# A change to a kernel

A Trainium2 kernel in Tile for eight cores. Each change is traced through the code before it is run; then its result is given, and at the end why.

## The reference

~~~python
import numpy as np
import jax
import jax.numpy as jnp
def _softmax(x, axis=-1):
    return jax.nn.softmax(x, axis=axis)
def _gelu(x):
    return jax.nn.gelu(x, approximate=True)
def _silu(x):
    return jax.nn.silu(x)
def _sigmoid(x):
    return jax.nn.sigmoid(x)
def _layernorm(x, axis=-1, eps=1e-5):
    m = jnp.mean(x, axis=axis, keepdims=True)
    v = jnp.var(x, axis=axis, keepdims=True)
    return (x - m) / jnp.sqrt(v + eps)
def _scatter_add(tgt, idx, src, axis=0):
    return tgt.at[idx].add(src)
def _segment_sum(src, seg, n):
    return jax.ops.segment_sum(src, seg, n)
kernel_name = 'mk_rec_standalone_d1_rec_5a0562'
def setup_float32(seed: int = 0):
    np.random.seed(seed)
    _w = jnp.asarray
    def _rec_inputs():
        import jax
        import jax.numpy as jnp
        _rk = jax.random.key(0)
        r_x = -0.000520686 + 1.00062 * jax.random.normal(jax.random.fold_in(_rk, 1), (1024, 64, 16), jnp.float32)
        return r_x
    r_x = _rec_inputs()
    def _L0_rec_setup():
        import jax, jax.numpy as jnp
        import numpy as np
        B, F, E = (2048, 64, 16)
        CROSS = [128, 128, 128]
        def _cin_forward(x, Ws, bs, fc_w, fc_b, split_half=True):
            x0 = x
            h = x
            xs = []
            n = len(Ws)
            for i in range(n):
                z = jnp.einsum('bfe,bge->bfge', x0, h)
                Bn, f0, fh, e = z.shape
                z = z.reshape(Bn, f0 * fh, e)
                y = jnp.einsum('oc,bce->boe', Ws[i], z) + bs[i][None, :, None]
                if split_half and i != n - 1:
                    half = y.shape[1] // 2
                    x_i, h = (y[:, :half, :], y[:, half:, :])
                else:
                    x_i, h = (y, y)
                xs.append(x_i)
            pooled = jnp.sum(jnp.concatenate(xs, axis=1), axis=2)
            return pooled @ fc_w.T + fc_b
        key = jax.random.key(0)
        ks = jax.random.split(key, 16)
        x = jax.random.normal(ks[0], (B, F, E), dtype=jnp.float32)
        prev = F
        ws, bs = ([], [])
        fc_in = 0
        for i, out_ch in enumerate(CROSS):
            in_ch = F * prev
            s = 1.0 / np.sqrt(in_ch)
            ws.append(jax.random.uniform(ks[1 + 2 * i], (out_ch, in_ch), jnp.float32, -s, s))
            bs.append(jax.random.uniform(ks[2 + 2 * i], (out_ch,), jnp.float32, -s, s))
            if i != len(CROSS) - 1:
                out_ch //= 2
            prev = out_ch
            fc_in += prev
        sfc = 1.0 / np.sqrt(fc_in)
        fc_w = jax.random.uniform(ks[10], (1, fc_in), jnp.float32, -sfc, sfc)
        fc_b = jax.random.uniform(ks[11], (1,), jnp.float32, -sfc, sfc)
        return {'x': x, 'W0': ws[0], 'b0': bs[0], 'W1': ws[1], 'b1': bs[1], 'W2': ws[2], 'b2': bs[2], 'fc_w': fc_w, 'fc_b': fc_b}
    _L0_rec_all = _L0_rec_setup()
    _L0_rec_in = {k: v for k, v in _L0_rec_all.items() if k in ('W0', 'b0', 'W1', 'b1', 'W2', 'b2', 'fc_w', 'fc_b', )}
    del _L0_rec_all
    return {
        "r_x": r_x,
        "L0_rec_W0": _L0_rec_in["W0"],
        "L0_rec_b0": _L0_rec_in["b0"],
        "L0_rec_W1": _L0_rec_in["W1"],
        "L0_rec_b1": _L0_rec_in["b1"],
        "L0_rec_W2": _L0_rec_in["W2"],
        "L0_rec_b2": _L0_rec_in["b2"],
        "L0_rec_fc_w": _L0_rec_in["fc_w"],
        "L0_rec_fc_b": _L0_rec_in["fc_b"],
    }
def reference_float32(r_x, L0_rec_W0, L0_rec_b0, L0_rec_W1, L0_rec_b1, L0_rec_W2, L0_rec_b2, L0_rec_fc_w, L0_rec_fc_b):
    import jax
    import jax.numpy as jnp
    def _L0_rec_ref(x, W0, b0, W1, b1, W2, b2, fc_w, fc_b):
        import jax, jax.numpy as jnp
        import numpy as np
        B, F, E = (2048, 64, 16)
        CROSS = [128, 128, 128]
        def _cin_forward(x, Ws, bs, fc_w, fc_b, split_half=True):
            x0 = x
            h = x
            xs = []
            n = len(Ws)
            for i in range(n):
                z = jnp.einsum('bfe,bge->bfge', x0, h)
                Bn, f0, fh, e = z.shape
                z = z.reshape(Bn, f0 * fh, e)
                y = jnp.einsum('oc,bce->boe', Ws[i], z) + bs[i][None, :, None]
                if split_half and i != n - 1:
                    half = y.shape[1] // 2
                    x_i, h = (y[:, :half, :], y[:, half:, :])
                else:
                    x_i, h = (y, y)
                xs.append(x_i)
            pooled = jnp.sum(jnp.concatenate(xs, axis=1), axis=2)
            return pooled @ fc_w.T + fc_b
        return _cin_forward(x, [W0, W1, W2], [b0, b1, b2], fc_w, fc_b)
    y = _L0_rec_ref(r_x, L0_rec_W0, L0_rec_b0, L0_rec_W1, L0_rec_b1, L0_rec_W2, L0_rec_b2, L0_rec_fc_w, L0_rec_fc_b)
    return y
def setup_inputs():
    return {k: jnp.asarray(v).astype(jnp.bfloat16) for k, v in setup_float32(0).items()}
def reference(**inputs):
    out = reference_float32(**{k: v.astype(jnp.float32) for k, v in inputs.items()})
    return jax.tree.map(lambda v: v.astype(jnp.bfloat16), out)
~~~

## The kernel

This version passes the check below.

~~~python
import numpy as np
import ml_dtypes
import concourse.bass as bass
from concourse import mybir
BF = mybir.dt.bfloat16
F32 = mybir.dt.float32
AF = mybir.ActivationFunctionType
ALU = mybir.AluOpType
CORES = ("core_a", "core_b", "hbm")
ALL = [list(range(8))]
BANKS = ((0, 3), (3, 6), (6, 9), (9, 12), (12, 14), (14, 16))
AT = [(i, e - lo) for i, (lo, hi) in enumerate(BANKS) for e in range(lo, hi)]
def input_shard_spec():
    return {"r_x": (CORES, None, None), "L0_rec_W0": (None, CORES), "L0_rec_W1": (None, CORES), "L0_rec_W2": (None, CORES)}
def kernel(tc, ins, outs):
    nc = tc.nc
    x, W0d, W1d, W2d = ins["r_x"], ins["L0_rec_W0"], ins["L0_rec_W1"], ins["L0_rec_W2"]
    b0d, b1d, b2d = ins["L0_rec_b0"], ins["L0_rec_b1"], ins["L0_rec_b2"]
    fcw, fcb = ins["L0_rec_fc_w"], ins["L0_rec_fc_b"]
    cst_d = nc.inline_tensor(np.eye(128, dtype=np.float32).astype(ml_dtypes.bfloat16), "consts")
    pv_ = nc.vector.partition_id()
    pa_ = nc.scalar.partition_id()
    def col(d):
        return d.rearrange("(p a) -> p a", a=1)
    with tc.sbuf_pool(name="s", bufs=1) as pool, tc.psum_pool(name="acc", bufs=1) as pacc, \
            tc.psum_pool(name="ring", bufs=2) as ring, tc.manual_schedule():
        VC, AC = nc.vector.tensor_copy, nc.scalar.copy
        warm = pool.tile([128, 512], BF, name="warm")
        nc.vector.memset(warm[:], 0.0)
        scrap = pool.tile([1, 8], BF, name="scrap")
        AC(scrap[:], warm[0:1, 0:8])
        fcs = pool.tile([128, 4], BF, name="fcs")
        fc0, fc2 = fcs[0:64, 0:1], fcs[:, 2:3]
        ones = pool.tile([128, 128], BF, name="ones")
        nc.gpsimd.memset(fcs[64:128, 0:2], 0.0)
        nc.gpsimd.memset(fcs[:, 3:4], 1.0 / 16.0)
        W2 = pool.tile([128, 8, 64], BF, name="W2")
        xt = pool.tile([128, 131, 16], BF, name="xt")
        xg = pool.tile([128, 128, 16], BF, name="xg")
        ident = pool.tile([128, 128], BF, name="ident")
        identf = pool.tile([128, 128], F32, name="identf")
        W1 = pool.tile([128, 8, 64], BF, name="W1")
        An = pool.tile([64, 8, 128], BF, name="An")
        W0t = pool.tile([64, 8, 64], BF, name="W0t")
        bP = pool.tile([128, 4], BF, name="bP")
        nc.gpsimd.memset(bP[:, 3:4], 0.0)
        KR = pool.tile([128, 2, 65], BF, name="KR")
        W = pool.tile([128, 2, 17, 65], BF, name="W")
        z = [pool.tile([128, 2048], BF, name=f"z{c}") for c in range(17)]
        HS = pool.tile([128, 16, 65], F32, name="HS")
        V2 = pool.tile([128, 128], BF, name="V2")
        LA = pool.tile([64, 8, 128], BF, name="LA")
        LT = pool.tile([65, 8, 128], BF, name="LT")
        sm = pool.tile([65, 3, 8], BF, name="sm")
        D = pool.tile([128, 4, 64], BF, name="D")
        every = pool.tile([1, 8, 128], BF, name="every")
        WAg = W[:, 0, 0:16, 0:64]
        WTg = W[:, 1, 0:16, :]
        nc.scalar.dma_start(out=ident[:], in_=cst_d[:, :])
        nc.scalar.dma_start(out=An[:, :, 0:64], in_=W0d[64:128, :].rearrange("p (a b) -> p a b", b=64))
        nc.sync.dma_start(out=xt[:, 0:64, :], in_=x[:, :, :])
        nc.sync.dma_start(out=fc2, in_=col(fcw[0, 128:256]))
        nc.sync.dma_start(out=W2[:].rearrange("p a b -> p (a b)"), in_=W2d[:, :])
        nc.sync.dma_start(out=fc0, in_=col(fcw[0, 0:64]))
        nc.sync.dma_start(out=W0t[:].rearrange("p a b -> p (a b)"), in_=W0d[0:64, :])
        nc.sync.dma_start(out=W1[:].rearrange("p a b -> p (a b)"), in_=W1d[:, :])
        nc.gpsimd.memset(KR[:], 0.0)
        nc.gpsimd.memset(ones[:], 1.0)
        nc.sync.dma_start(out=fcs[0:64, 1:2], in_=col(fcw[0, 64:128]))
        nc.gpsimd.memset(sm[:], 0.0)
        pads = {n: pool.tile([128, 2, 2, 64], BF, name=n) for n in ("SA", "ST")}
        for n in pads:
            nc.gpsimd.memset(pads[n][64:128], 0.0)
        nc.gpsimd.memset(D[:], 0.0)
        nc.gpsimd.memset(V2[0:64, :], 0.0)
        nc.gpsimd.memset(W[:, 0, :, 64:65], 0.0)
        nc.gpsimd.memset(W[64:128, 0, 16, 0:64], 0.0)
        nc.gpsimd.memset(HS[:, :, 64:65], 1.0)
        nc.gpsimd.memset(z[15][96:128, :].bitcast(F32), 1.0019378662109375)
        def heat(n, m=512):
            pw = ring.tile([128, 512], F32, name="r")
            for _ in range(n):
                nc.tensor.matmul(pw[:, 0:m], lhsT=warm[:, 0:128], rhs=warm[:, 0:m], start=True, stop=True, skip_group_check=True)
        def trp(ps, src, b, h, e0, e1):
            for e in range(e0, e1):
                nc.tensor.transpose(ps[:, e, :], src[:, b:b + 128, 8 * h + e], ident[:])
        def trh(src, b, h, slot):
            ps = pacc.tile([128, 8, 128], BF, name=f"H{slot}")
            trp(ps, src, b, h, 0, 8)
            return ps[:].rearrange("p a b -> p (a b)")
        G = {k: pool.tile([128, 2048], BF, name=f"g{k}") for k in (1, 2, 3, 4)}
        B = {b: pool.tile([128, 2048], BF, name=f"b{b}") for b in (0, 1, 2, 3)}
        XX = B[0]
        def chunk(k, b):
            return 4 * k - 1 - b
        def prod(k, b, eng=None, c0=0, c1=2048):
            n = 96 if (k, b) == (4, 0) else 128
            (eng or nc.vector).tensor_tensor(out=z[chunk(k, b)][0:n, c0:c1], in0=G[k][0:n, c0:c1],
                                             in1=B[b][0:n, c0:c1], op=ALU.mult)
        def after(a, b):
            tc.add_manual_dep(a.ins, b.ins.name, mybir.DependencyInfo(mybir.DependencyClass.Sync, mybir.DependencyReason.DATA),
                              reason="transfer order")
        def shift(t, top, bot, c0=0, c1=2048):
            a = nc.sync.dma_start(out=t[0:64, c0:c1], in_=XX[top:top + 64, c0:c1])
            nc.sync.dma_start(out=t[64:128, c0:c1], in_=XX[bot:bot + 64, c0:c1])
            return a
        def at(t, off, dims):
            f = t.rearrange("p a b -> p (a b)")[:, bass.ds(off, 1)]
            return bass.AP(f.tensor, f.offset, [list(f.ap[0])] + dims)
        r8 = pv_ * 8
        k4 = (pv_ // 2) * 4 + 4
        b3 = 3 - (pv_ % 2) * 2
        r8a = pa_ * 8
        early = pool.tile([1, 8, 128], BF, name="early")
        for o in (r8 + 1, r8 + 63, r8, k4, b3):
            nc.vector.memset(at(early[:], o, [[1, 1]]), 0.0)
        for o in (r8a, r8a + 5, r8a + 67, r8a + 4):
            AC(at(early[:], o, [[1, 1]]), warm[0:1, 0:1])
        def pack(pk, src, j0, n, o, reg, cp):
            st = 1 if o else -1
            cp(pk[:, :, :, o, j0:j0 + n], at(src, reg + j0 + (1 if o else 63), [[st, 16], [16 * st, 2], [129, n]]))
        def swap(L, pk, sem):
            v = pk[:].rearrange("p (s a) h o j -> p s (a h o) j", s=8)
            for i in range(2):
                cc.remote_dma_broadcast_einops(L[:, :, 64 * i:64 * i + 64].rearrange("p q (r j) -> p q r j", j=8), v,
                                               remote_sem=sem, rearrange="R p S q j -> S p q R j")
            cc.wait_inc(sem, 32, acquire=[L[:]])
        def both(L, m, name):
            S = pads[name]
            return S, nc.vector.tensor_tensor(out=S[0:m], in0=at(L[:], k4, [[512, 2], [272, 2], [1, 64]]),
                                              in1=at(L[:], b3 + 128, [[511, 2], [256, 2], [1, 64]]), op=ALU.add)
        def turn(S, m):
            pw = ring.tile([128, 2, m], F32, name="r")
            for j in range(2):
                nc.tensor.matmul(pw[:, j, :], lhsT=S[:, j].rearrange("p h f -> p (h f)"), rhs=ident[:, 0:m], start=True,
                                 stop=True, skip_group_check=True)
            return pw
        def turned(pw, m, name, cp):
            t = pool.tile([128, 2, m], BF, name=name)
            return t, cp(t[:], pw[:])
        cm = tc.collective(replica_groups=ALL, shared_outs=[V2[64:128, :], LA[:], LT[:], D[0:65, 0:3], WAg, WTg, every[:]], sems=7)
        cc = cm.__enter__()
        s_v2, s_la, s_lt, s_d, s_a, s_w, s_o = cc.sems
        def gather(out, src, sem):
            cc.remote_dma_broadcast_einops(out, src, remote_sem=sem, repeat="R p f -> S p R f")
        def spread(out, src, sem):
            cc.remote_dma_broadcast_einops(out.rearrange("p (r j) g -> p r j g", j=2), src, remote_sem=sem,
                                           repeat="R p j g -> S p R j g")
            cc.wait_inc(sem, 16, acquire=[out])
        heat(6)
        heat(1, 160)
        VC(xt[:, 64:128, :], xt[:, 0:64, :])
        VC(xt[:, 128:131, :], xt[:, 0:3, :])
        VC(xg[:, 0:64, :], xt[:, 4:68, :])
        AC(xg[:, 64:128, :], xt[:, 20:84, :])
        nc.gpsimd.tensor_copy(identf[:], ident[:])
        pv = ring.tile([128, 8], F32, name="r")
        for j in range(8):
            nc.tensor.matmul(pv[64:128, j:j + 1], lhsT=W2[:, j, :], rhs=fc2, start=True, stop=True,
                             skip_group_check=True)
        x0 = pacc.tile([128, 8, 128], BF, name="H0")
        trp(x0, xt, 0, 0, 0, 8)
        v2m = pool.tile([128, 8], BF, name="v2m")
        VC(v2m[64:128, :], pv[64:128, :])
        for i in range(2):
            gather(V2[64:128, 64 * i:64 * i + 64].rearrange("p (r f) -> p r f", f=8), v2m[64:128, :], s_v2)
        cc.wait_inc(s_v2, 32, acquire=[V2[64:128, :]])
        for i, bd in enumerate((b0d, b1d, b2d)):
            nc.sync.dma_start(out=bP[:, i:i + 1], in_=col(bd[:]))
        nc.sync.dma_start(out=bP[0:1, 3:4], in_=col(fcb[:]))
        nc.sync.dma_start(out=KR[96:97, 0, 0:64], in_=b0d[64:128].rearrange("(a p) -> a p", a=1))
        VC(An[:, :, 64:128], An[:, :, 0:64])
        pkA = pool.tile([64, 16, 2, 2, 8], BF, name="pkA")
        for o in range(2):
            pack(pkA, An[:], 0, 8, o, r8, VC)
        swap(LA, pkA, s_la)
        VC(XX[:, 0:1024], x0[:].rearrange("p a b -> p (a b)"))
        shift(G[2], 8, 24, 0, 1024)
        pkT = pool.tile([65, 16, 2, 2, 8], BF, name="pkT")
        pts = [pacc.tile([65, 4, 128], F32, name=f"H{4 + i}") for i in range(2)]
        for i in range(2):
            for h in range(2):
                nc.tensor.matmul(pts[i][64:65, :, 64 * h:64 * h + 64], lhsT=fc0, rhs=W0t[:, 4 * i:4 * i + 4, :],
                                 start=True, stop=True, skip_group_check=True)
        for i in range(2):
            for j in range(4):
                nc.tensor.matmul(pts[i][0:64, j, :], lhsT=W1[:, 4 * i + j, :], rhs=V2[:], start=True,
                                 stop=True, skip_group_check=True)
        x1 = trh(xt, 0, 1, 1)
        g1a = trh(xg, 0, 0, 2)
        for o in range(2):
            pack(pkT, pts[0][:], 0, 4, o, r8, VC)
        for o in range(2):
            pack(pkT, pts[1][:], 4, 4, o, r8a, AC)
        swap(LT, pkT, s_lt)
        for i in range(2):
            AC(sm[:, 0, 4 * i:4 * i + 4], at(pts[i][:], r8a + 4 * i, [[129, 4]]))
        AC(XX[:, 1024:2048], x1)
        SA, _ = both(LA, 64, "SA")
        tm = turn(SA, 64)
        am, _ = turned(tm, 64, "am", VC)
        VC(sm[0:64, 2, :], at(An[:], r8, [[129, 8]]))
        cs = pool.tile([128, 1], BF, name="cs")
        cj = pool.tile([128, 4], F32, name="cj")
        with nc.allow_low_precision("the constant is used in bf16"):
            nc.vector.tensor_tensor_reduce(out=cj[:], in0=fcs[:], in1=bP[:], scale=1.0, scalar=0.0, op0=ALU.mult, op1=ALU.add,
                                           accum_out=cs[:])
        spread(WAg, am[:], s_a)
        g1b = trh(xg, 0, 1, 3)
        pv1 = ring.tile([128, 4], F32, name="r")
        for j in range(4):
            nc.tensor.matmul(pv1[:, j:j + 1], lhsT=W1[:, 2 * j:2 * j + 2, :].rearrange("p a b -> p (a b)"), rhs=fcs[:, 1:2],
                             start=True, stop=True, skip_group_check=True)
        VC(G[1][:, 0:512], g1a[:, 0:512])
        AC(G[1][:, 1024:2048], g1b)
        ST, st_i = both(LT, 65, "ST")
        tm = turn(ST, 65)
        b1a = trh(xt, 1, 0, 4)
        VC(G[1][:, 512:1024], g1a[:, 512:1024])
        tmine, _ = turned(tm, 65, "tmine", VC)
        spread(WTg, tmine[:], s_w)
        for j in range(2):
            VC(sm[0:64, 1, j::2], pv1[64 * j:64 * j + 64, :])
        prod(1, 0, c1=512)
        cc.remote_dma_broadcast_einops(D[0:65, 0:3].rearrange("p t (r j) -> p t r j", j=8), sm[:], remote_sem=s_d,
                                       repeat="R p t j -> S p t R j")
        cc.wait_inc(s_d, 16, acquire=[D[0:65, 0:3]])
        prod(1, 0, c0=512, c1=1024)
        b1b = trh(xt, 1, 1, 5)
        nc.gpsimd.tensor_copy(z[16][64:128, :], XX[64:128, :])
        prod(1, 0, c0=1024)
        AC(B[1][:, 0:1024], b1a)
        AC(B[1][:, 1024:2048], b1b)
        after(shift(G[2], 8, 24, 1024, 2048), st_i)
        shift(G[3], 12, 28)
        shift(G[4], 16, 32)
        shift(B[2], 2, 2)
        shift(B[3], 3, 3)
        nc.scalar.activation(z[16][0:64, :], XX[0:64, :], AF.Square)
        prod(2, 0, c1=1024)
        prod(1, 1, c1=1024)
        prod(1, 1, c0=1024)
        prod(2, 0, c0=1024)
        prod(2, 1, c1=1024)
        prod(2, 1, nc.gpsimd, c0=1024)
        H = [pacc.tile([128, 3, 130], F32, name=f"H{i}") for i in range(6)]
        def mm(c, e, lo, hi, start, stop):
            o = H[AT[e][0]][:, AT[e][1], :]
            o, w = ((o[:, 0:64], W[:, 0, c, 0:64]) if hi == 64 else (o[:, 65:130], W[:, 1, c, :]) if lo == 64 else
                    (o.rearrange("p (a b) -> p a b", a=2), W[:, :, c, :]))
            nc.tensor.matmul(o, lhsT=z[c][:, 128 * e:128 * e + 128], rhs=w, start=start, stop=stop, skip_group_check=True)
        def form(c, lo, hi, first=False, e0=0, e1=16):
            for e in range(e0, e1):
                mm(c, e, lo, hi, first and AT[e][1] == 0, False)
        form(chunk(1, 0), 0, 64, first=True, e1=8)
        pu = ring.tile([128, 2], F32, name="r")
        nc.tensor.matmul(pu[:, 0:1], lhsT=V2[:], rhs=bP[:, 1:2], start=True, stop=True, skip_group_check=True)
        nc.tensor.matmul(pu[:, 1:2], lhsT=ones[:], rhs=cs[:], start=True, stop=True, skip_group_check=True)
        form(chunk(1, 0), 0, 64, first=True, e0=8, e1=12)
        AC(KR[96:97, 1, 64:65], pu[96:97, 1:2])
        AC(W[96:128, :, 15, :], KR[96:128])
        prod(3, 0, nc.gpsimd)
        form(chunk(1, 0), 64, 129, e1=12)
        pw = ring.tile([128, 2, 65], F32, name="r")
        nc.tensor.matmul(pw[:, 1, :], lhsT=D[:, 0:2, :].rearrange("p t f -> p (t f)"), rhs=ident[:, 0:65], start=True,
                         stop=True, skip_group_check=True)
        nc.tensor.matmul(pw[:, 0, :], lhsT=D[:, 2:4, :].rearrange("p t f -> p (t f)"), rhs=ident[:, 0:65], start=True, stop=True, skip_group_check=True)
        AC(W[:, :, 16, :], pw[:])
        AC(W[64:128, 1, 16, 64:65], pu[64:128, 0:1])
        form(chunk(2, 0), 0, 129, e1=8)
        form(chunk(1, 1), 0, 129, e1=8)
        form(chunk(1, 0), 0, 129, first=True, e0=12)
        form(chunk(1, 1), 0, 129, e0=8)
        form(chunk(2, 0), 0, 129, e0=8)
        form(chunk(2, 1), 0, 129, e1=8)
        form(16, 0, 129)
        form(chunk(2, 1), 0, 129, e0=8)
        plan = [(3, 1, 0), (4, 0, 0), (4, 1, 0), (1, 2, 0), (2, 2, 1), (3, 2, 0), (4, 2, 0), (1, 3, 0), (2, 3, 0),
                (3, 3, 2), (4, 3, 3)]
        for k, b, eng in plan:
            if eng == 2:
                prod(k, b, nc.gpsimd, c0=1024)
                prod(k, b, c1=1024)
            elif eng == 3:
                prod(k, b, c1=1024)
                prod(k, b, c0=1024)
            else:
                prod(k, b, nc.gpsimd if eng else None)
        for k, b in ((3, 1), (4, 0), (4, 1), (3, 0), (1, 2), (3, 2), (4, 2), (2, 2)):
            form(chunk(k, b), 0, 129)
        LAST = [chunk(1, 3), chunk(2, 3), chunk(3, 3), chunk(4, 3)]
        acc = pool.tile([128, 4], F32, name="accs")
        junk = pool.tile([128, 4], F32, name="junk")
        part = pool.tile([128, 1], F32, name="part")
        tot = [pool.tile([128, 1], BF, name=f"tot{i}") for i in range(2)]
        pr = ring.tile([1, 128], F32, name="r")
        for i, (e0, e1) in enumerate(BANKS):
            for c in LAST:
                for e in range(e0, e1):
                    mm(c, e, 0, 64, False, False)
            AC(HS[:, e0:e1, 0:64], H[i][:, 0:e1 - e0, 0:64])
        for i, (e0, e1) in enumerate(BANKS):
            for c in LAST:
                for e in range(e0, e1):
                    mm(c, e, 64, 129, False, c == LAST[-1])
            scr = pool.tile([128, 3, 65], F32, name=f"scr{i}")
            with nc.allow_low_precision("the output is bf16"):
                nc.vector.tensor_tensor_reduce(out=scr[:, 0:e1 - e0, :], in0=HS[:, e0:e1, :], in1=H[i][:, 0:e1 - e0, 65:130],
                                               scale=1.0, scalar=0.0, op0=ALU.mult, op1=ALU.add,
                                               accum_out=acc[:, i:i + 1] if i < 4 else tot[i - 4][:])
        nc.scalar.activation(junk[:], acc[:], AF.Copy, accum_out=part[:])
        nc.tensor.matmul(pr[:], lhsT=part[:], rhs=identf[:], start=True, stop=False)
        for i in range(2):
            nc.tensor.matmul(pr[:], lhsT=tot[i][:], rhs=ident[:], start=False, stop=i == 1)
        mine = pool.tile([1, 128], BF, name="mine")
        AC(mine[:], pr[:])
        gather(every[:], mine[:], s_o)
        cc.wait_inc(s_o, 16, acquire=[every[:]])
        cm.__exit__(None, None, None)
        nc.sync.dma_start(out=outs[0][:, :].rearrange("(o n) c -> o (n c)", o=1), in_=every[:].rearrange("p a b -> p (a b)"))
~~~

## The check

Each version is built for the chip and then run in the instruction-level simulator with its race detector on. The run must end, and the outputs must be finite and agree with the reference within bounds. A version can fail by a data race, a semaphore race, a deadlock, NaN or inf, wrong values, a read of memory that it has not written, or a refusal by the build. The simulator fills memory that was never written with NaN and refuses most reads of bytes that still belong to an earlier tile. Tile gives a tile its slot at its first write; tiles of one tag take their slots in the order in which the code first writes them, while other ready work may be reordered; a deadlock over slots is found when the kernel is built. The race detector takes semaphore waits and drains, with what follows from them, as order. Queue order serves between TensorE's matmuls and transposes, except in the row-tile case below; on another engine it does not order a compute instruction's write after an earlier compute instruction's read, whatever the distance. It also counts as data races, when nothing orders them, two engines on one PSUM bank and 32-partition quadrant, reads included; two matmuls from different row tiles of one tiling mode into one bank and quadrant; and two Pool instructions in which different Q7 cores both read or both write the same 16 partitions, the cores being counted from each operand's start partition. A wait on an engine's compute instruction covers its earlier compute instructions. Most reads of SBUF or PSUM bytes last written under another tensor's name are refused, padding included.

## Change 1, to the kernel above

~~~diff
--- before.py
+++ after.py
@@ -198,13 +198,13 @@
         AC(XX[:, 1024:2048], x1)
         SA, _ = both(LA, 64, "SA")
         tm = turn(SA, 64)
-        am, _ = turned(tm, 64, "am", VC)
         VC(sm[0:64, 2, :], at(An[:], r8, [[129, 8]]))
         cs = pool.tile([128, 1], BF, name="cs")
         cj = pool.tile([128, 4], F32, name="cj")
         with nc.allow_low_precision("the constant is used in bf16"):
             nc.vector.tensor_tensor_reduce(out=cj[:], in0=fcs[:], in1=bP[:], scale=1.0, scalar=0.0, op0=ALU.mult, op1=ALU.add,
                                            accum_out=cs[:])
+        am, _ = turned(tm, 64, "am", VC)
         spread(WAg, am[:], s_a)
         g1b = trh(xg, 0, 1, 3)
         pv1 = ring.tile([128, 4], F32, name="r")
@@ -213,23 +213,25 @@
                              start=True, stop=True, skip_group_check=True)
         VC(G[1][:, 0:512], g1a[:, 0:512])
         AC(G[1][:, 1024:2048], g1b)
+        b1a = pacc.tile([128, 8, 128], BF, name="H4")
+        trp(b1a, xt, 1, 0, 0, 4)
         ST, st_i = both(LT, 65, "ST")
         tm = turn(ST, 65)
-        b1a = trh(xt, 1, 0, 4)
+        trp(b1a, xt, 1, 0, 4, 8)
         VC(G[1][:, 512:1024], g1a[:, 512:1024])
         tmine, _ = turned(tm, 65, "tmine", VC)
         spread(WTg, tmine[:], s_w)
-        for j in range(2):
-            VC(sm[0:64, 1, j::2], pv1[64 * j:64 * j + 64, :])
         prod(1, 0, c1=512)
         cc.remote_dma_broadcast_einops(D[0:65, 0:3].rearrange("p t (r j) -> p t r j", j=8), sm[:], remote_sem=s_d,
                                        repeat="R p t j -> S p t R j")
         cc.wait_inc(s_d, 16, acquire=[D[0:65, 0:3]])
         prod(1, 0, c0=512, c1=1024)
+        for j in range(2):
+            VC(sm[0:64, 1, j::2], pv1[64 * j:64 * j + 64, :])
         b1b = trh(xt, 1, 1, 5)
         nc.gpsimd.tensor_copy(z[16][64:128, :], XX[64:128, :])
         prod(1, 0, c0=1024)
-        AC(B[1][:, 0:1024], b1a)
+        AC(B[1][:, 0:1024], b1a[:].rearrange("p a b -> p (a b)"))
         AC(B[1][:, 1024:2048], b1b)
         after(shift(G[2], 8, 24, 1024, 2048), st_i)
         shift(G[3], 12, 28)
@@ -256,20 +258,20 @@
         pu = ring.tile([128, 2], F32, name="r")
         nc.tensor.matmul(pu[:, 0:1], lhsT=V2[:], rhs=bP[:, 1:2], start=True, stop=True, skip_group_check=True)
         nc.tensor.matmul(pu[:, 1:2], lhsT=ones[:], rhs=cs[:], start=True, stop=True, skip_group_check=True)
-        form(chunk(1, 0), 0, 64, first=True, e0=8, e1=12)
         AC(KR[96:97, 1, 64:65], pu[96:97, 1:2])
         AC(W[96:128, :, 15, :], KR[96:128])
         prod(3, 0, nc.gpsimd)
-        form(chunk(1, 0), 64, 129, e1=12)
+        form(chunk(1, 0), 64, 129, e1=8)
+        form(chunk(1, 0), 0, 129, first=True, e0=8, e1=14)
+        form(chunk(2, 0), 0, 129, e1=8)
         pw = ring.tile([128, 2, 65], F32, name="r")
         nc.tensor.matmul(pw[:, 1, :], lhsT=D[:, 0:2, :].rearrange("p t f -> p (t f)"), rhs=ident[:, 0:65], start=True,
                          stop=True, skip_group_check=True)
         nc.tensor.matmul(pw[:, 0, :], lhsT=D[:, 2:4, :].rearrange("p t f -> p (t f)"), rhs=ident[:, 0:65], start=True, stop=True, skip_group_check=True)
         AC(W[:, :, 16, :], pw[:])
         AC(W[64:128, 1, 16, 64:65], pu[64:128, 0:1])
-        form(chunk(2, 0), 0, 129, e1=8)
         form(chunk(1, 1), 0, 129, e1=8)
-        form(chunk(1, 0), 0, 129, first=True, e0=12)
+        form(chunk(1, 0), 0, 129, first=True, e0=14)
         form(chunk(1, 1), 0, 129, e0=8)
         form(chunk(2, 0), 0, 129, e0=8)
         form(chunk(2, 1), 0, 129, e1=8)
~~~

### Trace

1. The hunks in order.
 - Hunk 1: the copy of `tm` into `am` moves behind the `An` copy and the `cs` reduction on VectorE. It touches tag "r", `sm` row 2, `cs` and semaphore s_a.
 - Hunk 2a: `b1a` becomes an explicit H4 tile, with transposes e 0-3 before `turn(ST, 65)` and 4-7 after. `AC(B[1]...)` takes the rearranged view.
 - Hunk 2b: the two copies of `pv1` into `sm[0:64, 1, j::2]` move below the broadcast of `sm`, its wait on s_d, and a `prod`.
 - Hunk 3: chunk 3's matmuls on e 8-13 become one pass over columns 0-129. Chunk 7's e 0-7 pass moves before `pw`, and the last first-pass starts at e0=14.

2. Does delaying `am` create a cycle? The reduction needs `fcs` and `bP`. The `bP` loads are issued on the sync queue after `cc.wait_inc(s_v2, 32...)`, and depend on neither `am` nor s_a. The `An` copy needs only `An`. So `am` merely comes later, still before `spread(WAg, am[:], s_a)`. No cycle forms.

3. Are ring slots still safe? First writes of tag "r" run: two heats, `pv`, SA's `tm`, `pv1`, ST's `tm`, `pu`, `pw`. With two slots, ST's `tm` takes SA's slot, freed by `am`, which is earlier in the code. `pu` takes ST's slot, freed by `tmine`, which precedes `pu`. `pw` takes `pv1`'s slot, freed by the moved `sm` copies, which still precede `pw`. All releases come earlier than the reuse.

4. Does the split `b1a` hit live data? H4 last held `pts[0]`, read by the VC packs and by `AC(sm[:, 0, 0:4], ...)`. Both precede the new tile's first write. Eight by 128 bf16 is 2048 bytes, one bank. These bf16 transposes do not accumulate, and the two halves are disjoint, so the bits cleared between them cost nothing. The only reader is the AC into `B[1][:, 0:1024]`, after both halves; its rearranged view is [128, 1024], matching the destination.

5. Are the accumulation flags right in hunk 3? `start` is `AT[e][1] == 0`, true at e = 0, 3, 6, 9, 12, 14.
 - The first form, e 0-7, columns 0-64, starts H0, H1 and H2. The 64-129 pass on e 0-7 has no start; its columns 65-129 have clear bits and are overwritten.
 - The new pass begins at e=8, index 2 of H2, without a start. The e=6 start cleared that bank, so e=8 overwrites its own columns. e=9 starts H3, and e=12 starts H4 with e=13 following.
 - The final pass, e 14-15, starts H5. Chunk 3 thus reaches every e once in both halves, and each bank starts once, before anything accumulates there.
 - H4 as an accumulator follows the AC from `b1a`, which is already in the code above. This closes.

6. Does chunk 7 early read something unready? chunk(2,0) is 7; both halves of `prod(2, 0)` stand before the forms. `W[:, :, 7, :]` comes from WAg and WTg, acquired by s_a and s_w. Column 64 of the A half is zeroed by a memset. It needs nothing from `pw`, which supplies only chunk 16. It closes.

7. What does the moved `sm` copy feed? `nc.gpsimd.memset(sm[:], 0.0)` clears all rows. Row 0 comes from `AC(sm[:, 0, ...])`, row 2 from the `An` copy. Row 1, partitions 0-63, is written only by `VC(sm[0:64, 1, j::2], pv1[...])`. The broadcast takes the whole of `sm[:]`, and is now recorded before those copies. Tile records that later write as following the earlier read, so the broadcast carries the memset's zeros. No second broadcast follows: `sm` has no other sender and D no other source after the wait.

8. Can the later write instead race with the send? That pair is an ordinary write after read on a tile in one core, which Tile tracks; `manual_schedule` keeps code order. The zeros were written, so neither NaN nor an unwritten read appears.

9. What do the zeros change? `D[:, 0:2, :]` transposed gives `pw[64:128, 1, 0:64]` = D row 1, copied into `W[64:128, 1, 16, 0:64]`. This multiplies `z[16][64:128]`, which is x itself. `pv1` is fc_w[64:128] through W1, so the pooled first half of layer two vanishes. Its scale: coefficients near 8·0.036·0.009 = 0.0026, h near 0.58, 65536 products: about 0.39. Layer one's term is about 0.67. The loss is large for every batch row.

10. Weighing: scheduling, banks and flags hold. The stale broadcast is certain on every schedule and yields finite outputs missing one term. A race on `sm` is only a remote alternative. Forecast: wrong values.

Verdict before the run: it gives wrong values (chance of passing: 3 in 100).

### Result

The version gave wrong values.

~~~text
AssertionError: relative error 4.526142e-01 > 2e-2
assert 0.4526142343801391 < 0.02
~~~

## Trying a fix

Steps 7 and 9 found it: the relative error 4.526142e-01 against 2e-2 fits `D` row 1 staying zero, because `sm` is broadcast before `pv1` reaches row 1. Both `VC` copies must precede that send; behind the first `prod` they still stand later than before change 1.

~~~diff
--- before.py
+++ after.py
@@ -223,10 +223,10 @@
         spread(WTg, tmine[:], s_w)
         prod(1, 0, c1=512)
+        for j in range(2):
+            VC(sm[0:64, 1, j::2], pv1[64 * j:64 * j + 64, :])
         cc.remote_dma_broadcast_einops(D[0:65, 0:3].rearrange("p t (r j) -> p t r j", j=8), sm[:], remote_sem=s_d,
                                        repeat="R p t j -> S p t R j")
         cc.wait_inc(s_d, 16, acquire=[D[0:65, 0:3]])
         prod(1, 0, c0=512, c1=1024)
-        for j in range(2):
-            VC(sm[0:64, 1, j::2], pv1[64 * j:64 * j + 64, :])
         b1b = trh(xt, 1, 1, 5)
         nc.gpsimd.tensor_copy(z[16][64:128, :], XX[64:128, :])
~~~

The broadcast now reads `sm` after all three rows are written, so `D` row 1 carries the pooled term and chunk 16 regains it. `pv1` is released before `pw` needs its slot, and no semaphore count changes. The wrong values could have hidden a second fault in the split `b1a` or the reordered forms, but their starts, banks and readiness agree with the code, so that risk is small. Chance of passing: 93 in 100.

The patched version was refused by the build.

~~~text
(TensorCopy: I-240)Source Kernel "test_kernel:timed_kernel"File "kernel.py",line 121 [INTERNAL_ERROR] [NCC_IBIR243] Access pattern out of bounds. Pattern: [[1024,64],[-1,16],[-16,2],[129,8]] - Please open a support ticket at https:/issues/new. You may also be able to obtain more information using the 'XLA_IR_DEBUG' and 'XLA_HLO_DEBUG' environment variables.
~~~

### A second try, on top of the first

The build refused the version, so the run neither confirms nor refutes the first cause, and its `sm` edit stays. The message names a TensorCopy at line 121, the `cp` of `pack`. Its pattern, rows of 1024 on 64 partitions, is the read of `An` with `o` = 0: steps -1 and -16 reach 15 + 16 = 31 elements below the start. The true start is `r8 + 63`, so the lowest address is 32 or more and the highest 63 + 903 + 56 = 1022; the access is legal. Likely the register-held start counts as zero in that check. No edited line touches this copy, and why it was accepted before is not visible. A repair needs a register-based read that only steps upward: start at `reg + j0 + 32` and reverse the destination, whose start is static.

~~~diff
--- before.py
+++ after.py
@@ -113,11 +113,12 @@
         r8a = pa_ * 8
         early = pool.tile([1, 8, 128], BF, name="early")
-        for o in (r8 + 1, r8 + 63, r8, k4, b3):
+        for o in (r8 + 1, r8 + 32, r8, k4, b3):
             nc.vector.memset(at(early[:], o, [[1, 1]]), 0.0)
-        for o in (r8a, r8a + 5, r8a + 67, r8a + 4):
+        for o in (r8a, r8a + 5, r8a + 36, r8a + 4):
             AC(at(early[:], o, [[1, 1]]), warm[0:1, 0:1])
         def pack(pk, src, j0, n, o, reg, cp):
-            st = 1 if o else -1
-            cp(pk[:, :, :, o, j0:j0 + n], at(src, reg + j0 + (1 if o else 63), [[st, 16], [16 * st, 2], [129, n]]))
+            d = pk[:, 15:16, 1:2, 0, j0:j0 + n]
+            d = pk[:, :, :, 1, j0:j0 + n] if o else bass.AP(d.tensor, d.offset, [list(d.ap[0]), [-32, 16], [-16, 2], [1, n]])
+            cp(d, at(src, reg + j0 + (1 if o else 32), [[1, 16], [16, 2], [129, n]]))
         def swap(L, pk, sem):
             v = pk[:].rearrange("p (s a) h o j -> p s (a h o) j", s=8)
~~~

Reads now span 0 to 31 + 903 = 934 above the register, inside 1024 even if the start counts as zero. The reversed write starts at 15·32 + 16 + j0 = 496 + j0 and ends at j0, so each element keeps its place. The new risk is a static write with negative steps, which a tool may refuse. The unexplained trigger could also strike another register-based access, and the values are still untested after the first edit. Chance of passing: 66 in 100.

The patched version passed the check.

The pass bears out the moved `sm` copies, though it does not test them apart from the rewritten `pack`; the patched version was not run on a chip. The patch cures the fault and gives up the two copies' place behind the second `prod`. "A repair needs a register-based read that only steps upward" is too strong: the kernel above passed with steps -1 and -16. The zero start stays a guess. "Reads now span 0 to 31 + 903 = 934 above the register" names the wrong base: the 934 is counted from the start of the read, and with `o` = 0 and `j0` = 0 that start is 32 above the register, so the read covers 32 to 966 above it.

## Why change 1 failed

The rule that decides the case is that a dependency follows code order. A later write to `sm` waits for the earlier send's read and never feeds it, and a broadcast with `repeat=` pushes what the sender's tile holds. The waiting is Tile's tracking of accesses; what `sm` holds at the send comes from the code. Before the change both `VC` copies of `pv1` stood above the send. A chip would be harmed too, since the program itself sends zeros; not run.

The refusal of the first try is a separate matter. The refused read steps downward from a register-held start, and its true addresses stay inside `An`. The kernel above passed with the same read, so downward steps alone do not bring the refusal about, and the runs do not show what set it off. The last try turned the read upward and reversed the destination, which keeps every element's place, and the build accepted that form. Whether the check takes the start as zero is not established.

The trace in hindsight. Steps 7 and 9 decided it, and their cause was right. Step 9's 0.39 and 0.67 recount correctly; layer three adds roughly 0.31, so the lost term is about 0.46 of a whole of about 0.84. Step 3's list "`pu`, `pw`" stops short: `pr` is also a first write of tag "r", after `pw`, and takes `pw`'s slot; `pw`'s one reader comes earlier in the code, so its closure stands. Step 8's "`manual_schedule` keeps code order" is a guess about the builder that neither the printed code nor a message shows; the verdict needs only that a dependency follows code order. The finite result fits its claim that neither NaN nor an unwritten read appears. The wrong values did not settle step 5's flags; the patched version keeps those forms and passes, which agrees with its trace. Step 1's "a `prod`" undercounts: the copies moved below two, `prod(1, 0, c1=512)` and `prod(1, 0, c0=512, c1=1024)`, which does not change the verdict. Step 9's "large for every batch row" overstates: 0.39 is a typical size, and a single row may lose less. The trace named no second fault; the refusal at `pack` showed only after the first try, whose lines do not touch that copy.

To carry over. When a copy into a staging tile is moved, check that it still precedes in code the send that reads the tile. An earlier memset makes the stale bytes legal zeros, so the loss appears only in the values.
